# A change to a kernel

A Trainium2 kernel in raw Bass. Each change is traced through the code before it is run; then its result is given, and at the end why.

## The inputs

From the reference program:

~~~python
kernel_name = 'mk_flamingo_gated_d1_seqx_r2_ab2b24'
~~~

The reference program's inputs, by name, type and shape:

~~~text
x: float32 [4, 1024, 512]
ctx_1024: float32 [4, 1024, 512]
mask_BxS2_ik0: int32 [4, 1024]
g_xattn: float32 [1]
g_ffn: float32 [1]
L0_xattn_Wq: float32 [512, 512]
L0_xattn_bq: float32 [512]
L0_xattn_Wk: float32 [512, 512]
L0_xattn_bk: float32 [512]
L0_xattn_Wv: float32 [512, 512]
L0_xattn_bv: float32 [512]
L0_xattn_Wo: float32 [512, 512]
L0_xattn_bo: float32 [512]
L0_ffn_W1: float32 [2048, 512]
L0_ffn_b1: float32 [2048]
L0_ffn_W2: float32 [512, 2048]
L0_ffn_b2: float32 [512]
~~~

## The kernel

This version passes the check below. Parts that the changes do not touch are left out, as marked.

~~~python
from contextlib import ExitStack
import concourse.bass as bass
from concourse import mybir
F32 = mybir.dt.float32
F16 = mybir.dt.float16
BF16 = mybir.dt.bfloat16
I32 = mybir.dt.int32
ALU = mybir.AluOpType
ACT = mybir.ActivationFunctionType
AX = mybir.AxisListType
RMAX = bass.bass_isa.ReduceOp.max
P = 128
B, S, D, H, DK, F = 4, 1024, 512, 16, 32, 2048
TOK = B * S
DC = D // P
FC = F // P
HALF = 512
GH = P // DK
GROUPS = B * H // GH
# ... lines 20 to 29 left out
MAGIC = 12582912.0
def hold(eng, semaphore, value, passed):
    eng.wait_ge(semaphore, value)
    eng.sem_inc(passed, 1)
def ffn_piece(d, b, s):
    return d["W2T"].rearrange("(q c p) e -> q p c e", c=DC, p=P)[b] if s else d["W1T"].rearrange("(q p) f -> q p f", p=P)[b]
def stage_project(nc, d, k):
    with ExitStack() as ctx:
        sb = lambda n, s, t: ctx.enter_context(nc.sbuf_tensor(n, s, t))
        sem = lambda n: ctx.enter_context(nc.semaphore(n))
# ... lines 40 to 47 left out
        stats = sb("ln_stats", [P, 4, 6], F32)
        mv = sb("ln_mean_var", [P, 4, 2], F32)
        std = sb("ln_std", [P, 4], F32)
# ... lines 51 to 62 left out
        tp = [ctx.enter_context(nc.psum_tensor(f"xn_turned{i}", [P, HALF], F32)) for i in range(2)]
        RING = 6
        pj = [ctx.enter_context(nc.psum_tensor(f"proj{i}", [P, HALF], F32)) for i in range(RING)]
        x_loaded, c_loaded, m_loaded, w_loaded = ([sem(f"{n}_loaded{i}") for i in range(2)] for n in ("x", "ctx", "mask", "ffn_w"))
        w_topped = sem("ffn_w_topped")
        stats_done, aggr_done, std_ready, rstd_ready = sem("stats_done"), sem("aggr_done"), sem("std_ready"), sem("rstd_ready")
# ... lines 69 to 71 left out
        projected, evacuated = sem("projected"), sem("evacuated")
        sp_passed, dve_passed, pool_passed = sem("sp_passed"), sem("dve_passed"), sem("pool_passed")
# ... lines 74 to 81 left out
        block = ctx.enter_context(nc.Block())
# ... lines 83 to 92 left out
            def load(b, s, first=False):
                n = 2 * b + s
                if not first:
                    hold(sp, cl_ready, n + 1, sp_passed)
                    sp.dma_start(c_in[:, s], d["ctxT"][b].rearrange("(c p) t -> p c t", p=P)[:, :, s * HALF:(s + 1) * HALF]).then_inc(c_loaded[s], 16)
                    hold(sp, xn_ready, 4 * (n + 1), sp_passed)
                    sp.dma_start(x_in[:, s], d["x"][b].rearrange("(h t p) e -> h p t e", h=2, p=P)[s]).then_inc(x_loaded[s], 16)
                hold(sp, keep_ready, n + 1, sp_passed)
                sp.dma_start(m_in[:, s], d["mask"].rearrange("(b o) t -> b o t", o=1)[b][:, s * HALF:(s + 1) * HALF].to_broadcast([P, HALF])).then_inc(m_loaded[s], 16)
                hold(sp, w_topped, n + 1, sp_passed)
                sp.dma_start(w_raw[:, s] if s == 0 else w_raw[:, s].rearrange("p (c e) -> p c e", e=D), ffn_piece(d, b, s)).then_inc(w_loaded[s], 16)
# ... lines 104 to 245 left out
        def _(act):
# ... lines 247 to 253 left out
            def chunk(b, s, last):
                n = 2 * b + s
                for e in range(4):
                    act.wait_ge(projected, OUT * (n + 2) + e + 1)
                    act.wait_ge(km_ready, 4 * n + e + 1)
                    nc.scalar.activation(kf[:, e], pj[e % RING][:], ACT.Identity, scale=1 / W_UP,
                                         bias=k.bk[:, e:e + 1]).then_inc(evacuated, 1)
# ... lines 261 to 278 left out
                for e in range(4):
                    act.wait_ge(projected, OUT * (n + 2) + 9 + e)
                    act.wait_ge(q_lo, 4 * n + e + 1)
                    nc.scalar.activation(qf[:, e], pj[(8 + e) % RING][:], ACT.Identity, scale=1 / W_UP,
                                         bias=k.bq[:, e:e + 1]).then_inc(evacuated, 1)
# ... lines 284 to 301 left out
        def _(dve):
# ... lines 303 to 328 left out
            def chunk(b, s, last):
                n = 2 * b + s
                dve.wait_ge(keep_ready, n + 3)
                dve.wait_ge(stored[s], 16 * STORES * (b + 1))
                for e in range(4):
                    dve.wait_ge(evacuated, OUT * (n + 1) + e + 1)
                    dve.wait_ge(k_lo, 4 * n + e + 1)
                    nc.vector.tensor_tensor(km[:, e], kf[:, e], keep[:], ALU.mult).then_inc(km_ready, 1)
                    dve.wait_ge(km_ready, 4 * (n + 1) + e + 1)
                    nc.vector.tensor_copy(kh[:, s, e], km[:, e]).then_inc(k_hi, 1)
                    dve.wait_ge(k_hi, 4 * n + e + 1)
                    nc.vector.tensor_tensor(kl[:, s, e], km[:, e], kh[:, s, e], ALU.subtract).then_inc(k_lo, 1)
                for c in range(DC):
                    dve.wait_ge(xh_ready, DC * n + c + 1)
                    nc.vector.tensor_tensor(xl[:, c], tp[c % 2][:], xh[:, c], ALU.subtract).then_inc(xl_ready, 1)
                if not last:
                    layer_norm(b + s, 1 - s)
                dve.wait_ge(w_loaded[s], 16 * (b + 1))
                nc.vector.tensor_reduce(k.w_top[:, s, bass.ds(b, 1)], w_raw[:, s], AX.X, ALU.max, apply_absolute_value=True).then_inc(w_topped, 1)
                for e in range(4):
                    dve.wait_ge(evacuated, OUT * (n + 1) + 9 + e)
                    nc.vector.tensor_copy(qh[:, s, e], qf[:, e]).then_inc(q_hi, 1)
                    dve.wait_ge(q_hi, 4 * n + e + 1)
                    nc.vector.tensor_tensor(ql[:, s, e], qf[:, e], qh[:, s, e], ALU.subtract).then_inc(q_lo, 1)
            def low_weight(i):
                dve.wait_ge(hi_done, i + 1)
                nc.vector.scalar_tensor_tensor(out=k.wl[:, i], in0=raw[:, i], scalar=W_UP, in1=k.wh[:, i],
                                               op0=ALU.mult, op1=ALU.subtract).then_inc(lo_done, 1)
# ... lines 357 to 359 left out
            nc.vector.tensor_reduce(any_kept[:], row_keep, AX.X, ALU.max).then_inc(row_step, 1)
            dve.wait_ge(row_step, 2)
            nc.vector.tensor_scalar(key_rows[:, 0], row_keep, MAX_ROW, any_kept[:, 0:1], ALU.mult, ALU.mult)
            nc.vector.tensor_scalar(row_keep, row_keep, BIAS_K, -BIAS_K, ALU.mult, ALU.add).then_inc(row_step, 1)
            dve.wait_ge(row_step, 3)
            nc.vector.tensor_scalar(key_rows[:, 1], row_keep, any_kept[:, 0:1], None, ALU.mult).then_inc(row_step, 1)
            low_weight(0)
            dve.wait_ge(first_ch_ready, 1)
            nc.vector.tensor_tensor(cl[:, 0], c_in[:, 0], ch[:, 0], ALU.subtract).then_inc(cl_ready, 1)
# ... lines 369 to 374 left out
            nc.vector.tensor_scalar(k.b2[:], k.b2[:], k.gate[:, 1:2], None, ALU.mult)
            nc.vector.tensor_scalar(k.gate_up[:], k.gate[:, 0:1], 1 / W_UP, None, ALU.mult)
            low_weight(3)
            chunks(dve, chunk)
STACK_LOADS = 7 + GH
def load_stacks(sp, d, k, q, ks, t, loaded):
    part = lambda name: d[name].rearrange("t (h p) s -> t p h s", p=DK)[t]
    for i, name in enumerate(("QH", "QH", "QL")):
        sp.dma_start(q[i * DK:(i + 1) * DK], part(name)).then_inc(loaded, 16)
    for i, name in enumerate(("KH", "KL", "KH")):
        sp.dma_start(ks[i * DK:(i + 1) * DK], part(name)).then_inc(loaded, 16)
    sp.dma_start(q[3 * DK:P], k.q_rows[:]).then_inc(loaded, 16)
    for h in range(GH):
# ... lines 388 to 393 stand in the diff
        STEPS = 2 * KP
        SU = STEPS * GH
        MU = GH * S // P
        RING = 3
        NB = 3
        BLOCKS = HALF // DK
        stacks = k.w_int[:].rearrange("p i n -> p (i n)").bitcast(F16).rearrange("p (i h s) -> p i h s", i=4, h=GH)
# ... lines 401 to 403 left out
        prob = k.x2[:, 0:16].rearrange("p (s h j) e -> p s h j e", s=2, h=GH)
        pair = k.x2[:, 16:24].rearrange("p (s h) e -> p s h e", s=2)
        mraw = sb("row_max", [P, MU], F32)
        xt = sb("max_rows", [P, S], F16)
        osum = sb("o_taken_out", [P, HALF], F32)
        sums = sb("sums_turned", [P, BLOCKS, DK], F32)
        some = sb("sum_reciprocal", [P, BLOCKS], F32)
        rec = sb("sum_reciprocal_rows", [P, HALF], F32)
        on = sb("o_norm", [P, HALF], F32)
        oh = sb("o_hi", [P, 2, HALF], F16)
        ol = sb("o_lo", [P, 2, HALF], F16)
# ... lines 415 to 420 stand in the diff
        scores_done, exp_done, pair_done = sem("scores_done"), sem("exp_done"), sem("pair_summed")
        max_scored, max_done = sem("max_scored"), sem("max_done")
        e_ready, x_turned, xt_copied = sem("minus_max_ready"), sem("minus_max_turned"), sem("max_rows_copied")
        pv_done, o_summed, o_taken, sums_taken = sem("pv_done"), sem("o_summed"), sem("o_taken"), sem("sums_taken")
        some_ready, rec_ready = sem("reciprocal_ready"), sem("reciprocal_rows_ready")
        on_ready, oh_ready, ol_ready = sem("o_norm_ready"), sem("o_hi_ready"), sem("o_lo_ready")
        o_stored = [sem(f"o_stored{i}") for i in range(2)]
        block = ctx.enter_context(nc.Block())
# ... lines 429 to 463 left out
        def _(sp):
            def load(t, buf):
                if t >= 2:
                    sp.wait_ge(scores_done, SU * t)
                if t == 0:
                    sp.sem_inc(loaded[0], 16 * STACK_LOADS)
                else:
                    load_stacks(sp, d, k, qs[buf], ks[buf], t, loaded[buf])
                if t >= 2:
                    sp.wait_ge(pv_done, STEPS * (t - 1) + 2)
                sp.dma_start(v[buf][:], d["V"][t]).then_inc(loaded[buf], 16)
            def max_rows(t, buf, x):
                sp.wait_ge(xt_copied, 2 * t + x + 1)
                cols = slice(x * HALF, (x + 1) * HALF)
                for h in range(GH):
                    sp.dma_start(qs[buf][3 * DK:P, h, cols], xt[h * XR:(h + 1) * XR, cols]).then_inc(rows_landed[x], 16)
            def body(t, u, buf, first, prepare):
                if t + 2 < GROUPS:
                    load(t + 2, (buf + 2) % NB)
                max_rows(t, buf, 1)
                if not first:
# ... lines 485 to 490 stand in the diff
                cols = slice(hf * HALF, (hf + 1) * HALF)
                sp.dma_start(d["OH"][t][:, cols], oh[:, hf]).then_inc(o_stored[hf], 16)
                sp.dma_start(d["OL"][t][:, cols], ol[:, hf]).then_inc(o_stored[hf], 16)
            load(0, 0)
            load(1, 1)
            for i in range(2):
                load_x(sp, d, k, 0, i, x_loaded[i])
# ... lines 498 to 505 stand in the diff
                if kind == "S":
                    pe.wait_ge(exp_done, SU * (t + 1) + i + 1)
                elif kind == "M":
                    pe.wait_ge(max_done, MU * (t + 1) + i + 1)
                elif kind == "N":
                    pe.wait_ge(max_done, MU * t + i + 1)
                elif kind == "X":
# ... lines 513 to 515 left out
            def maximum(slot, i, buf):
                h, q = head_and_tile(i)
                for j in range(2):
                    for c in range(0, P, DK):
                        last = nc.tensor.matmul(ring[slot][c:c + DK, j], qs[buf][:, h, q * P + c:q * P + c + DK],
                                                ks[buf][:, h, j * HALF:(j + 1) * HALF], tile_position=(0, c), start=True, stop=True)
                last.then_inc(max_scored, 1)
            def turn(slot, x, t):
                pe.wait_ge(e_ready, 2 * t + x + 1)
                for j in range(4):
                    for c in range(0, P, DK):
                        last = nc.tensor.matmul(ring[slot][c:c + DK, 0, j * P:(j + 1) * P], k.extra[:, 4 * x + j, c:c + DK], k.id16[:],
                                                tile_position=(0, c), start=True, stop=True)
                last.then_inc(x_turned, 1)
            def product(s, part, t, buf):
                hf, kp = divmod(s, KP)
                if part < 2:
                    kt = 2 * kp + part
                    if part == 0:
                        pe.wait_ge(exp_done, SU * (t + 1) + GH * (s + 1))
                        if kp == 0:
                            pe.wait_ge(o_taken, 2 * t + hf)
                    for h in range(GH):
                        last = nc.tensor.matmul(oacc[h * DK:(h + 1) * DK], v[buf][:, kt, h * DK:(h + 1) * DK], prob[:, s % 2, h, part],
                                                tile_position=(0, h * DK), start=(kt == 0), stop=(kt == KT - 1))
                    if kt == KT - 1:
                        last.then_inc(o_summed, 1)
                else:
                    pe.wait_ge(pair_done, SU * t + GH * (s + 1))
                    if kp == 0:
                        pe.wait_ge(sums_taken, 2 * t + hf)
                    for h in range(GH):
                        last = nc.tensor.matmul(dacc[h * DK:(h + 1) * DK], k.ones[:], pair[:, s % 2, h],
                                                tile_position=(0, h * DK), start=(kp == 0), stop=(kp == KP - 1))
                    last.then_inc(pv_done, 1)
            def body(t, u, buf, first, prepare):
                at = 0
                seen = [(kind, i, t - 1) for kind, i in (PREPARE if first else RINGED)[-RING:]]
                for kind, i in FULL:
                    if kind == "V":
                        s, part = i
# ... lines 557 to 567 left out
                    if kind == "S":
                        s, h = divmod(i, GH)
                        hf, kp = divmod(s, KP)
                        if kp == 0 and h == 0:
                            pe.wait_ge(rows_landed[hf], 16 * GH * (t + 2))
                        for j in range(2):
                            kt = 2 * kp + j
                            for c in range(0, P, DK):
                                last = nc.tensor.matmul(ring[slot][c:c + DK, j], ks[buf][:, h, kt * P + c:kt * P + c + DK],
                                                        qs[buf][:, h, hf * HALF:(hf + 1) * HALF], tile_position=(0, c), start=True, stop=True)
                        last.then_inc(scores_done, 1)
# ... lines 579 to 584 left out
                    else:
                        turn(slot, i, t + (kind == "X"))
            pe.sem_inc(pv_done, STEPS + 2)
            pe.sem_inc(scores_done, 2 * SU)
            pe.wait_ge(loaded[0], 16 * LOADS)
            for n, (kind, i) in enumerate(PREPARE):
                if n >= RING:
                    before, j = PREPARE[n - RING]
                    pe.wait_ge(max_done if before == "M" else xt_copied, j + 1)
                if kind == "M":
                    maximum((n + FROM) % RING, i, 0)
                else:
                    turn((n + FROM) % RING, i, 0)
# ... lines 598 to 603 stand in the diff
                for i in range(SU):
# ... lines 605 to 614 stand in the diff
                act.wait_ge(rows_landed[x], 16 * GH * (t + 1))
                act.wait_ge(x_turned, 2 * (t + 1) + x + 1)
                nc.scalar.copy(xt[:, x * HALF:(x + 1) * HALF], ring[slot][:, 0]).then_inc(xt_copied, 1)
            def take_out(hf, t):
                n = 2 * t + hf
                act.wait_ge(on_ready, n + 1)
                act.wait_ge(o_summed, n + 1)
                nc.scalar.copy(osum[:], oacc[:]).then_inc(o_taken, 1)
            def high(hf, t):
                n = 2 * t + hf
                bias = k.bv[:, t:t + 1]
                act.wait_ge(on_ready, n + 2)
                act.wait_ge(o_stored[hf], 32 * (t + 1))
                nc.scalar.activation(oh[:, hf], on[:], ACT.Identity, bias=bias).then_inc(oh_ready, 1)
            def body(t, u, buf, first, prepare):
                at = 0
                for kind, i in FULL:
# ... lines 632 to 635 left out
                    if kind == "S":
                        s, h = divmod(i, GH)
                        if h == 0:
                            act.wait_ge(pv_done, STEPS * (t + 1) + s + 1)
                        act.wait_ge(scores_done, SU * (t + 2) + i + 1)
                        nc.scalar.activation(prob[:, s % 2, h], ring[slot][:], ACT.Exp, scale=SM_SCALE).then_inc(exp_done, 1)
                        if (s, h) == (KP, 3):
                            take_out(0, t)
                        if (s, h) == (0, 3) and not first:
                            take_out(1, t - 1)
                        if (s, h) == (KP + 3, 0):
                            high(0, t)
                        if (s, h) == (3, 0) and not first:
# ... lines 649 to 654 stand in the diff
            for n, (kind, i) in enumerate(PREPARE):
                if kind == "X":
                    copy_rows((n + FROM) % RING, i, 0)
# ... lines 658 to 663 stand in the diff
                half, at = divmod(i, MU // 2)
                dve.wait_ge(max_scored, MU * t + i + 1)
                nc.vector.tensor_reduce(mraw[:, i:i + 1], ring[slot][:], AX.XY, ALU.max).then_inc(max_done, 1)
                if at == MU // 2 - 1:
                    dve.wait_ge(max_done, MU * t + i + 1)
                    dve.wait_ge(x_turned, 2 * t + half + 1)
                    tiles = slice(half * KT // 2, (half + 1) * KT // 2)
                    ex = k.extra[:].rearrange("p q (h r) -> p h r q", r=XR)
                    nc.vector.tensor_scalar(ex[:, :, 0, tiles], mraw[:, half * MU // 2:(half + 1) * MU // 2].rearrange("p (h q) -> p h q", h=GH),
                                            -1 / MAX_ROW, None, ALU.mult).then_inc(e_ready, 1)
            def sums_out(hf, t):
                n = 2 * t + hf
                dve.wait_ge(pv_done, STEPS + 2 + STEPS * t + (hf + 1) * KP)
                nc.vector.transpose(sums[:].rearrange("p b j -> p (b j)"), dacc[:]).then_inc(sums_taken, 1)
            def invert(hf, t):
                n = 2 * t + hf
                dve.wait_ge(sums_taken, n + 1)
                nc.vector.reciprocal(some[:], sums[:, :, 0]).then_inc(some_ready, 1)
# ... lines 682 to 684 left out
            def normalize(hf, t):
                n = 2 * t + hf
                dve.wait_ge(rec_ready, n + 1)
                dve.wait_ge(o_taken, n + 1)
                dve.wait_ge(oh_ready, n)
                nc.vector.tensor_tensor(on[:], osum[:], rec[:], ALU.mult).then_inc(on_ready, 1)
            def low(hf, t):
                n = 2 * t + hf
                bias = k.bv[:, t:t + 1]
                dve.wait_ge(oh_ready, n + 1)
                nc.vector.scalar_tensor_tensor(out=ol[:, hf], in0=on[:], scalar=bias, in1=oh[:, hf],
                                               op0=ALU.add, op1=ALU.subtract).then_inc(ol_ready, 1)
            AFTER = {(1, 0): sums_out, (2, 0): invert, (2, 2): normalize, (3, 2): low}
            def body(t, u, buf, first, prepare):
                at = 0
                for s in range(STEPS):
                    m = 0
                    for kind, i in units(s):
# ... lines 703 to 712 left out
                                maximum(slot, i, t + 1)
                            m += kind in "MN"
                        if kind in "MN" and (s % KP, m - 1) in AFTER:
                            piece = AFTER[s % KP, m - 1]
                            if s >= KP:
# ... lines 718 to 723 stand in the diff
                dve.sem_inc(o_stored[hf], 32)
            for n, (kind, i) in enumerate(PREPARE):
                if kind == "M":
                    maximum((n + FROM) % RING, i, 0)
# ... lines 728 to 886 stand in the diff
        sem = lambda n: ctx.enter_context(nc.semaphore(n))
        TILES, TC = TOK // P, TOK // S
        PER = TILES // TC
        UNITS = TC * FC
        NG, NX, NQ = 8, 8, 2
        xs = sb("x_scaled", [P, NX, D], F32)
        xq = sb("xq", [P, NQ, D], BF16)
        xqT = sb("xqT", [P, 2, DC, S], BF16)
        g = sb("gelu", [P, NG, S], F32)
        coef = sb("scale_shift", [P, 2, TILES], F32)
        par = Params(nc, ctx, "x")
        RING = 4
        ring = [ctx.enter_context(nc.psum_tensor(f"hid{i}", [P, 2, HALF], F32)) for i in range(RING)]
# ... lines 900 to 906 left out
        block = ctx.enter_context(nc.Block())
# ... lines 908 to 919 left out
        def _(sp):
            for u in range(STORED):
                sp.wait_ge(gelu_done, u + 1)
                sp.dma_start(d["G"][u // FC][u % FC], gelu(u)).then_inc(stored[u % NG], 16)
            for i in range(NG):
                sp.wait_ge(stored[i], 16 * STORED // NG)
        @block.gpsimd
        def _(pool):
            def bias(c):
                x2 = k.x2[:, 4 * c:4 * (c + 1)]
                nc.gpsimd.tensor_tensor(x2, x2, k.b2[:].rearrange("p (o e) -> p o e", o=1).to_broadcast([P, 4, D]), ALU.add)
            def scale(i):
# ... lines 932 to 935 left out
                nc.gpsimd.tensor_scalar(xs[:, i % NX], k.x2[:, i], coef[:, 0, i:i + 1], coef[:, 1, i:i + 1],
                                        ALU.mult, ALU.add).then_inc(scaled, 1)
# ... lines 938 to 957 left out
        def _(dve):
            par.params(nc, dve, k, k.top2, k.w_scale[:, 0:1], turned, spread)
            nc.vector.tensor_scalar(coef[:, 0], k.rstd2[:], par.inv, None, ALU.mult).then_inc(coef_ready, 1)
            nc.vector.tensor_scalar(coef[:, 1], k.shift2[:], par.inv, None, ALU.mult).then_inc(coef_ready, 1)
            for i in range(PER):
                dve.wait_ge(odd_scaled if i % 2 else first_scaled, i // 2 + 1)
                nc.vector.tensor_scalar(xs[:, i], xs[:, i], par.hi, MAGIC, ALU.min, ALU.add).then_inc(first_rounded, 1)
                dve.wait_ge(first_rounded, i + 1)
                if i >= NQ:
                    dve.wait_ge(xq_turned, i - NQ + 1)
                nc.vector.tensor_scalar(xq[:, i % NQ], xs[:, i], -MAGIC, par.lo, ALU.add, ALU.max).then_inc(first_quantized, 1)
            for r, (first, n) in enumerate(RUNS):
                dve.wait_ge(gelu_done, first + n)
                run = g[:, first % NG:first % NG + n] if first < STORED else k.kept[:, first - STORED:first - STORED + n]
                run = run.rearrange("p n t -> p (n t)")
                nc.vector.tensor_reduce(k.toph[:, r, 0:1], run, AX.X, ALU.max)
                nc.vector.tensor_reduce(k.toph[:, r, 1:2], run, AX.X, ALU.min, negate=True).then_inc(top_step, 1)
        @block.tensor
        def _(pe):
            par.across(nc, pe, k, turned, spread)
            for n, (kind, i) in enumerate(FLOW):
# ... lines 979 to 982 left out
                if kind == "T":
# ... lines 984 to 987 left out
                    for c in range(DC):
                        last = nc.tensor.transpose(out[:, 0].bitcast(BF16)[:, c * P:(c + 1) * P], xq[:, i % NQ, c * P:(c + 1) * P], k.idb[:])
# ... lines 990 to 994 left out
                for j in range(2):
                    for c in range(DC):
                        last = nc.tensor.matmul(out[:, j], k.w_int[:, 0, c * F + m * P:c * F + (m + 1) * P],
# ... lines 998 to 1001 left out
        def _(act):
            def scale(i):
                nc.scalar.activation(xs[:, i], k.x2[:, i], ACT.Identity, scale=coef[:, 0, i:i + 1],
                                     bias=coef[:, 1, i:i + 1]).then_inc(first_scaled, 1)
# ... lines 1006 to 1014 left out
            for n, (kind, i) in enumerate(FLOW):
# ... lines 1016 to 1032 left out
                nc.scalar.activation(gelu(i), src[:].rearrange("p j t -> p (j t)"), ACT.Gelu,
                                     bias=k.b1[:, i % FC:i % FC + 1], scale=par.both).then_inc(gelu_done, 1)
class Params:
    def __init__(self, nc, ctx, name):
        sb = lambda n, s: ctx.enter_context(nc.sbuf_tensor(f"{name}_{n}", s, F32))
        self.top, self.all, self.par = sb("top", [P, 2]), sb("top_all", [P, 2]), sb("par", [P, 8])
        self.diag = ctx.enter_context(nc.sbuf_tensor(f"{name}_top_diagonal", [2, 2], F32))
        self.column = ctx.enter_context(nc.sbuf_tensor(f"{name}_top_column", [2, 1], F32))
        self.top_ready = ctx.enter_context(nc.semaphore(f"{name}_top_ready"))
        self.top_turned = ctx.enter_context(nc.semaphore(f"{name}_top_turned"))
        self.diag_ready = ctx.enter_context(nc.semaphore(f"{name}_top_diagonal_ready"))
        self.all_ready = ctx.enter_context(nc.semaphore(f"{name}_top_all_ready"))
        self.step = ctx.enter_context(nc.semaphore(f"{name}_params_step"))
        self.scale, self.inv, self.zp, self.lo, self.hi, self.both = (self.par[:, i:i + 1] for i in range(6))
# ... lines 1047 to 1074 left out
def stage_down(nc, d, k):
    with ExitStack() as ctx:
        sb = lambda n, s, t: ctx.enter_context(nc.sbuf_tensor(n, s, t))
        sem = lambda n: ctx.enter_context(nc.semaphore(n))
        CH = 2 * B
        Q = 4
        NQ = FC // Q
# ... lines 1082 to 1087 left out
        banks = [ctx.enter_context(nc.psum_tensor(f"down{i}", [P, D], F32)) for i in range(8)]
# ... lines 1089 to 1103 left out
        block = ctx.enter_context(nc.Block())
        @block.sync
        def _(sp):
            for at, (n, q) in enumerate(LOADED):
                if at >= NG:
                    sp.wait_ge(quantized, ORDER.index(LOADED[at - NG]) + 1)
                sp.dma_start(g[:, at % NG], d["G"][n // 2].rearrange("m p t -> p m t")[:, q * Q:(q + 1) * Q, (n % 2) * HALF:(n % 2 + 1) * HALF]).then_inc(g_in[at % NG], 16)
            n = CHUNKS[-1]
            for t in range(4):
                sp.wait_ge(y_ready, 4 * (CH - 1) + t + 1)
                sp.dma_start(d["out"][n // 2].rearrange("(h t p) e -> h t p e", h=2, p=P)[n % 2][t], k.x2[:, 4 * n + t]).then_inc(last_stored, 16)
            sp.wait_ge(last_stored, 16 * 4)
        @block.gpsimd
        def _(pool):
            for c, n in enumerate(CHUNKS[:-1]):
                pool.wait_ge(y_ready, 4 * (c + 1))
                pool.dma_start(d["out"][n // 2].rearrange("(h t p) e -> h p t e", h=2, p=P)[n % 2], k.x2[:, 4 * n:4 * (n + 1)]).then_inc(y_stored, 16)
            pool.wait_ge(y_stored, 16 * (CH - 1))
        @block.vector
        def _(dve):
# ... lines 1124 to 1131 left out
            def round_off(i):
                src, _ = piece(i)
# ... lines 1134 to 1156 left out
        def _(act):
            for i in range(PIECES):
                c, q = i // NQ, ORDER[i][1]
                act.wait_ge(rounded, i + 1)
                if c >= 2:
                    act.wait_ge(multiplied, c - 1)
                nc.scalar.activation(hq[:, c % 2, q * Q:(q + 1) * Q], piece(i)[0], ACT.Identity,
                                     bias=k.minus_magic[:, 0:1]).then_inc(quantized, 1)
        @block.tensor
        def _(pe):
            par.across(nc, pe, k, turned, spread)
            for c in range(CH):
                for i in range(FC):
                    m = ORDER[NQ * c + i // Q][1] * Q + i % Q
                    if i % Q == 0:
                        pe.wait_ge(quantized, NQ * c + i // Q + 1)
                    if i == 0 and c >= 2:
                        pe.wait_ge(y_ready, 4 * (c - 1))
                    for t in range(4):
                        last = nc.tensor.matmul(banks[4 * (c % 2) + t][:], hq[:, c % 2, m, t * P:(t + 1) * P],
                                                k.w_int[:, 1, m * D:(m + 1) * D], start=(i == 0), stop=(i == FC - 1))
                last.then_inc(multiplied, 1)
def build(nc, d):
# ... lines 1180 to 1182 left out
    with ExitStack() as ctx:
        sb = lambda n, s, t: ctx.enter_context(nc.sbuf_tensor(n, s, t))
        k.gate, k.gate_up = sb("gates", [P, 2], F32), sb("gate_up", [P, 1], F32)
# ... lines 1186 to 1189 left out
        k.eps = sb("eps", [P, 1], F32)
        k.w_scale = sb("w_scale", [P, 2], F32)
        k.magic, k.minus_magic = sb("magic", [P, 1], F32), sb("minus_magic", [P, 1], F32)
        k.w_top = sb("w_piece_max", [P, 2, B], F32)
        k.top2 = sb("xn2_extrema", [P, TOK // P, 2], F32)
        k.rstd2, k.shift2 = sb("ln2_rstd", [P, TOK // P], F32), sb("ln2_shift", [P, TOK // P], F32)
        k.x2 = sb("x2", [P, TOK // P, D], F32)
        k.w_int = sb("ffn_w_int", [P, 2, DC * F], BF16)
        with ExitStack() as attention:
            sa = lambda n, s, t: attention.enter_context(nc.sbuf_tensor(n, s, t))
            k.wh, k.wl = sa("w_hi", [P, 4, DC, D], F16), sa("w_lo", [P, 4, DC, D], F16)
            k.ch, k.cl = sa("ctxT_hi", [P, 2, DC, HALF], F16), sa("ctxT_lo", [P, 2, DC, HALF], F16)
            k.xb = [t[:].rearrange("p s c t -> p (s c t)").bitcast(F32).rearrange("p (t e) -> p t e", e=D) for t in (k.ch, k.cl)]
            with ExitStack() as inner:
                si = lambda n, s, t: inner.enter_context(nc.sbuf_tensor(n, s, t))
                k.bq, k.bk, k.bv = si("bq_cols", [P, DC], F32), si("bk_cols", [P, DC], F32), si("bv_cols", [P, GROUPS], F32)
                k.id16 = si("identity_f16", [P, P], F16)
                k.ones = si("ones", [P, DK], F32)
                k.x_in, k.c_in = (k.x2[:, 8 * i:8 * (i + 1)].rearrange("p (s t) e -> p s t e", s=2) for i in range(2))
                k.qs0, k.ks0 = (k.x2[:, 24 + 4 * i:28 + 4 * i].rearrange("p t e -> p (t e)").bitcast(F16).rearrange("p (h s) -> p h s", h=GH)
                                for i in range(2))
                k.q_rows = si("query_row_consts", [XR, GH, S], F16)
# ... lines 1212 to 1218 stand in the diff
        stage_down(nc, d, k)
_SCRATCH = {"QH": ((GROUPS, P, S), F16), "QL": ((GROUPS, P, S), F16), "KH": ((GROUPS, P, S), F16), "KL": ((GROUPS, P, S), F16),
            "V": ((GROUPS, P, KT, P), F32), "key_rows": ((GROUPS, XR, S), F16), "OH": ((GROUPS, P, S), F16),
            "OL": ((GROUPS, P, S), F16), "G": ((TOK // S, FC, P, S), F32)}
def kernel(**inputs):
    import numpy as np
# ... lines 1225 to 1245 left out
~~~

## The check

Each version is built for the chip and then run in the instruction-level simulator with its race detector on. The run must end, and the outputs must be finite and agree with the reference within bounds. A version can fail by a data race, a semaphore race, a deadlock, NaN or inf, wrong values, a read of memory that it has not written, or a refusal by the build. The simulator fills memory that was never written with NaN and refuses most reads of bytes that still belong to an earlier tile.

## Change 1, to the kernel above

~~~diff
--- before.py
+++ after.py
@@ -388,6 +388,7 @@
         sp.dma_start(ks[3 * DK:P, h], d["key_rows"][t]).then_inc(loaded, 16)
 def stage_attend(nc, d, k):
     with ExitStack() as ctx:
+        out = OutputBuffers(nc, ctx, k)
         sb = lambda n, s, t: ctx.enter_context(nc.sbuf_tensor(n, s, t))
         sem = lambda n: ctx.enter_context(nc.semaphore(n))
         KP = KT // 2
@@ -415,6 +416,7 @@
         ring = [ctx.enter_context(nc.psum_tensor(f"ring{i}", [P, 2, HALF], F32)) for i in range(RING)]
         oacc = ctx.enter_context(nc.psum_tensor("o_acc", [P, HALF], F32))
         dacc = ctx.enter_context(nc.psum_tensor("sum_acc", [P, HALF], F32))
+        banks = [r[:, j] for r in ring for j in range(2)] + [oacc[:], dacc[:]]
         loaded = [sem(f"group_loaded{i}") for i in range(NB)]
         rows_landed = [sem(f"max_rows_landed{i}") for i in range(2)]
         x_loaded = [sem(f"x_ahead_loaded{i}") for i in range(2)]
@@ -485,6 +487,10 @@
                     store(t - 1, 1)
                 if prepare:
                     max_rows(t + 1, (buf + 1) % NB, 0)
+                else:
+                    for s in range(2):
+                        sp.wait_ge(o_stored[s], 32 * (GROUPS // B + 1))
+                        out.load_o(sp, d, 0, s)
                 store(t, 0)
             def store(t, hf):
                 sp.wait_ge(ol_ready, 2 * t + hf + 1)
@@ -498,8 +504,7 @@
             max_rows(0, 0, 0)
             steps(sp, body)
             store(GROUPS - 1, 1)
-            for hf in range(2):
-                sp.wait_ge(o_stored[hf], 32 * (GROUPS + 1))
+            out.sync(nc, sp, d, k, o_stored)
         @block.tensor
         def _(pe):
             def after(kind, i, t):
@@ -598,6 +603,8 @@
             steps(pe, body)
             for part in range(3):
                 product(STEPS - 1, part, GROUPS - 1, (GROUPS - 1) % NB)
+            pe.wait_ge(exp_done, SU * (GROUPS + 1))
+            out.tensor(nc, pe, k, banks, {6: (o_taken, 2 * GROUPS), 7: (sums_taken, 2 * GROUPS)})
         @block.gpsimd
         def _(pool):
             def body(t, u, buf, first, prepare):
@@ -605,10 +612,12 @@
                     s, h = divmod(i, GH)
                     pool.wait_ge(exp_done, SU * (t + 1) + i + 1)
                     nc.gpsimd.tensor_tensor(pair[:, s % 2, h], prob[:, s % 2, h, 0], prob[:, s % 2, h, 1], ALU.add).then_inc(pair_done, 1)
+            out.weight_maximum(nc, pool)
             for i in range(2):
                 pool.wait_ge(x_loaded[i], 16)
                 add_output_bias(nc, k, i)
             steps(pool, body)
+            out.gpsimd(nc, pool, k)
         @block.scalar
         def _(act):
             def copy_rows(slot, x, t):
@@ -649,6 +658,8 @@
                             high(1, t - 1)
                     elif kind in "XY":
                         copy_rows(slot, i, t + (kind == "X"))
+            for s in range(2):
+                out.load_w(act, d, 0, s)
             act.sem_inc(exp_done, SU)
             for x in range(2):
                 act.sem_inc(rows_landed[x], 16 * GH)
@@ -658,6 +669,7 @@
             steps(act, body)
             take_out(1, GROUPS - 1)
             high(1, GROUPS - 1)
+            out.scalar(nc, act, d, k)
         @block.vector
         def _(dve):
             def maximum(slot, i, t):
@@ -718,6 +730,7 @@
                                 piece(0, t)
                             elif not first:
                                 piece(1, t - 1)
+            nc.vector.tensor_reduce(out.w_max[:], k.w_top[:], AX.X, ALU.max).then_inc(out.w_max_ready, 1)
             dve.sem_inc(x_turned, 2)
             dve.sem_inc(on_ready, 1)
             for hf in range(2):
@@ -728,159 +741,142 @@
             steps(dve, body)
             for piece in (sums_out, invert, normalize, low):
                 piece(1, GROUPS - 1)
+            out.vector(nc, dve, k, banks)
 def load_x(eng, d, k, b, s, loaded):
     eng.dma_start(k.xb[s], d["x"][b].rearrange("(h t p) e -> h p t e", h=2, p=P)[s]).then_inc(loaded, 16)
 def add_output_bias(nc, k, s):
     return nc.gpsimd.tensor_tensor(k.xb[s], k.xb[s], k.bo[:].rearrange("p (o e) -> p o e", o=1).to_broadcast([P, 4, D]), ALU.add)
-def stage_output(nc, d, k):
-    with ExitStack() as ctx:
+class OutputBuffers:
+    def __init__(self, nc, ctx, k):
         sb = lambda n, s, t: ctx.enter_context(nc.sbuf_tensor(n, s, t))
         sem = lambda n: ctx.enter_context(nc.semaphore(n))
         TILES = TOK // P
-        oh = sb("o_hi_in", [P, 2, GH, HALF], F16)
-        ol = sb("o_lo_in", [P, 2, GH, HALF], F16)
-        w = sb("ffn_w_in", [P, 2, F], F32)
-        w_max, w_all, w_inv = sb("w_max", [P, 2], F32), sb("w_max_all", [P, 2], F32), sb("w_inverse", [P, 2], F32)
-        stats = sb("ln2_stats", [P, 4, 6], F32)
-        mv = sb("ln2_mean_var", [P, TILES, 2], F32)
-        ext = sb("x2_row_extrema", [P, 2, TILES], F32)
-        std = sb("ln2_std", [P, TILES], F32)
-        spare = sb("table_spare", [P, 1], F32)
-        banks = [ctx.enter_context(nc.psum_tensor(f"out_proj{i}", [P, D], F32)) for i in range(8)]
-        o_in, x_loaded, w_loaded = ([sem(f"{n}{i}") for i in range(2)] for n in ("o_loaded", "x_again_loaded", "ffn_w_loaded"))
-        xb_ready, projected, x2_ready, x2_topped = sem("x_bias_ready"), sem("out_projected"), sem("x2_ready"), sem("x2_topped")
-        sp_passed, act_passed = sem("sp_passed"), sem("act_passed")
-        stats_done, aggr_done, std_ready = sem("stats2_done"), sem("aggr2_done"), sem("std2_ready")
-        w_max_ready, w_all_ready, w_step = sem("w_max_ready"), sem("w_max_all_ready"), sem("w_scale_step")
-        w_inv_ready, w_clipped, w_rounded, w_done = sem("w_inverse_ready"), sem("w_clipped"), sem("w_rounded"), sem("w_integers_ready")
-        end_step = sem("ln2_step")
-        block = ctx.enter_context(nc.Block())
-        @block.sync
-        def _(sp):
-            def load_o(b, s):
+        self.oh, self.ol = k.wh[:, 0:GH // 2], k.wl[:, 0:GH // 2]
+        self.w = sb("ffn_w_in", [P, 2, F], F32)
+        self.w_max, self.w_all, self.w_inv = sb("w_max", [P, 2], F32), sb("w_max_all", [P, 2], F32), sb("w_inverse", [P, 2], F32)
+        self.stats = sb("ln2_stats", [P, 4, 6], F32)
+        self.mv = sb("ln2_mean_var", [P, TILES, 2], F32)
+        self.ext = sb("x2_row_extrema", [P, 2, TILES], F32)
+        self.std = sb("ln2_std", [P, TILES], F32)
+        self.spare = sb("table_spare", [P, 1], F32)
+        self.o_in, self.x_loaded, self.w_loaded = ([sem(f"{n}{i}") for i in range(2)] for n in ("o_loaded", "x_again_loaded", "ffn_w_loaded"))
+        self.xb_ready, self.projected, self.x2_ready, self.x2_topped = sem("x_bias_ready"), sem("out_projected"), sem("x2_ready"), sem("x2_topped")
+        self.stats_done, self.aggr_done, self.std_ready = sem("stats2_done"), sem("aggr2_done"), sem("std2_ready")
+        self.w_max_ready, self.w_all_ready, self.w_step = sem("w_max_ready"), sem("w_max_all_ready"), sem("w_scale_step")
+        self.w_inv_ready, self.w_clipped, self.w_rounded, self.w_done = sem("w_inverse_ready"), sem("w_clipped"), sem("w_rounded"), sem("w_integers_ready")
+        self.end_step = sem("ln2_step")
+    def load_o(self, sp, d, b, s):
+        cols = slice(s * HALF, (s + 1) * HALF)
+        groups = lambda name: d[name].rearrange("(b g) p t -> b p g t", g=GH)[b]
+        sp.dma_start(self.oh[:, s], groups("OH")[:, :, cols]).then_inc(self.o_in[s], 16)
+        sp.dma_start(self.ol[:, s], groups("OL")[:, :, cols]).then_inc(self.o_in[s], 16)
+    def load_w(self, act, d, b, s):
+        w = self.w[:, s] if s == 0 else self.w[:, s].rearrange("p (c e) -> p c e", e=D)
+        act.dma_start(w, ffn_piece(d, b, s)).then_inc(self.w_loaded[s], 16)
+    def sync(self, nc, sp, d, k, o_stored):
+        for b in range(1, B):
+            for s in range(2):
                 n = 2 * b + s
-                cols = slice(s * HALF, (s + 1) * HALF)
-                groups = lambda name: d[name].rearrange("(b g) p t -> b p g t", g=GH)[b]
-                hold(sp, projected, 4 * (n + 1), sp_passed)
-                sp.dma_start(oh[:, s], groups("OH")[:, :, cols]).then_inc(o_in[s], 16)
-                sp.dma_start(ol[:, s], groups("OL")[:, :, cols]).then_inc(o_in[s], 16)
+                sp.wait_ge(o_stored[s], 32 * (GROUPS // B * (b + 1) + 1))
+                sp.wait_ge(self.projected, 4 * (n - 1))
+                self.load_o(sp, d, b, s)
+                sp.wait_ge(self.x2_ready, 4 * (n + 1))
+                load_x(sp, d, k, b, s, self.x_loaded[s])
+    def weight_maximum(self, nc, pool):
+        pool.wait_ge(self.w_max_ready, 1)
+        nc.gpsimd.partition_all_reduce(self.w_all[:], self.w_max[:], P, bass.bass_isa.ReduceOp.max).then_inc(self.w_all_ready, 1)
+    def gpsimd(self, nc, pool, k):
+        def clip_w(b, s):
+            pool.wait_ge(self.w_rounded, 2 * b + s + 1)
+            nc.gpsimd.tensor_scalar(self.w[:, s], self.w[:, s], MAGIC + 127.0, MAGIC - 127.0, ALU.min, ALU.max).then_inc(self.w_clipped, 1)
+        pool.sem_inc(self.xb_ready, 2)
+        for b in range(B - 1):
             for s in range(2):
-                load_o(0, s)
-            with sp.Fori(0, B - 1) as b:
-                for s in range(2):
-                    load_o(b + 1, s)
-                    hold(sp, x2_ready, 4 * (2 * b + s + 3), sp_passed)
-                    load_x(sp, d, k, b + 1, s, x_loaded[s])
-        @block.gpsimd
-        def _(pool):
-            pool.wait_ge(w_max_ready, 1)
-            nc.gpsimd.partition_all_reduce(w_all[:], w_max[:], P, bass.bass_isa.ReduceOp.max).then_inc(w_all_ready, 1)
-            def clip_w(b, s):
-                pool.wait_ge(w_rounded, 2 * b + s + 1)
-                nc.gpsimd.tensor_scalar(w[:, s], w[:, s], MAGIC + 127.0, MAGIC - 127.0, ALU.min, ALU.max).then_inc(w_clipped, 1)
-            pool.sem_inc(xb_ready, 2)
-            for b in range(B - 1):
-                for s in range(2):
-                    clip_w(b, s)
-                    pool.wait_ge(x_loaded[s], 16 * (b + 1))
-                    add_output_bias(nc, k, s).then_inc(xb_ready, 1)
+                clip_w(b, s)
+                pool.wait_ge(self.x_loaded[s], 16 * (b + 1))
+                add_output_bias(nc, k, s).then_inc(self.xb_ready, 1)
+        for s in range(2):
+            clip_w(B - 1, s)
+    def tensor(self, nc, pe, k, banks, free):
+        pe.sem_inc(self.projected, 8)
+        for b in range(B):
             for s in range(2):
-                clip_w(B - 1, s)
-        @block.tensor
-        def _(pe):
-            pe.sem_inc(projected, 8)
-            with pe.Fori(0, B) as b:
-                for s in range(2):
-                    n = 2 * b + s
-                    pe.wait_ge(o_in[s], 32 * (b + 1))
-                    for t in range(4):
-                        pe.wait_ge(x2_ready, 4 * n + t + 1)
-                        for g in range(GH):
-                            a, al = oh[:, s, g, t * P:(t + 1) * P], ol[:, s, g, t * P:(t + 1) * P]
-                            for part, (l, r) in enumerate(((a, k.wh), (a, k.wl), (al, k.wh))):
-                                last = nc.tensor.matmul(banks[4 * s + t][:], l, r[:, 3, g], start=(g == 0 and part == 0),
-                                                        stop=(g == GH - 1 and part == 2))
-                        last.then_inc(projected, 1)
-        @block.scalar
-        def _(act):
-            out = k.w_int[:].rearrange("p i (b n) -> p i b n", b=B)
-            def load(b, s):
-                act.dma_start(w[:, s] if s == 0 else w[:, s].rearrange("p (c e) -> p c e", e=D), ffn_piece(d, b, s)).then_inc(w_loaded[s], 16)
-            def quarter(b, more):
-                for s in range(2):
-                    act.wait_ge(w_loaded[s], 16 * (b + 1))
-                    nc.scalar.activation(w[:, s], w[:, s], ACT.Identity, scale=w_inv[:, s:s + 1], bias=k.magic[:, 0:1]).then_inc(w_rounded, 1)
-                for s in range(2):
-                    act.wait_ge(w_clipped, 2 * b + s + 1)
-                    nc.scalar.activation(out[:, s, bass.ds(b, 1)].rearrange("p b n -> p (b n)"), w[:, s], ACT.Identity,
-                                         bias=k.minus_magic[:, 0:1]).then_inc(w_done, 1)
-                    if more:
-                        hold(act, w_done, 2 * b + s + 1, act_passed)
-                        load(b + 1, s)
-            act.wait_ge(o_in[0], 32)
+                n = 2 * b + s
+                pe.wait_ge(self.o_in[s], 32 * (b + 1))
+                for t in range(4):
+                    pe.wait_ge(self.x2_ready, 4 * n + t + 1)
+                    if b == 0 and 4 * s + t in free:
+                        pe.wait_ge(*free[4 * s + t])
+                    for g in range(GH):
+                        a, al = self.oh[:, s, g, t * P:(t + 1) * P], self.ol[:, s, g, t * P:(t + 1) * P]
+                        for part, (l, r) in enumerate(((a, k.wh), (a, k.wl), (al, k.wh))):
+                            last = nc.tensor.matmul(banks[4 * s + t], l, r[:, 3, g], start=(g == 0 and part == 0),
+                                                    stop=(g == GH - 1 and part == 2))
+                    last.then_inc(self.projected, 1)
+    def scalar(self, nc, act, d, k):
+        out = k.w_int[:].rearrange("p i (b n) -> p i b n", b=B)
+        nc.scalar.activation(self.spare[:], k.eps[:], ACT.Sqrt)
+        act.wait_ge(self.w_inv_ready, 1)
+        for b in range(B):
             for s in range(2):
-                load(0, s)
-            nc.scalar.activation(spare[:], k.eps[:], ACT.Sqrt)
-            act.wait_ge(w_inv_ready, 1)
-            with act.Fori(0, B - 1) as b:
-                quarter(b, True)
-            quarter(B - 1, False)
-            act.wait_ge(aggr_done, TILES)
-            nc.scalar.activation(std[:], mv[:, :, 1], ACT.Sqrt, bias=k.eps[:, 0:1]).then_inc(std_ready, 1)
-            nc.scalar.activation(spare[:], k.eps[:], ACT.Gelu)
-        @block.vector
-        def _(dve):
-            nc.vector.tensor_reduce(w_max[:], k.w_top[:], AX.X, ALU.max).then_inc(w_max_ready, 1)
-            dve.sem_inc(x2_ready, 8)
-            dve.wait_ge(w_all_ready, 1)
-            nc.vector.tensor_scalar(k.w_scale[:], w_all[:], 1 / 127.0, 1e-8, ALU.mult, ALU.max).then_inc(w_step, 1)
-            dve.wait_ge(w_step, 1)
-            nc.vector.reciprocal(w_inv[:], k.w_scale[:]).then_inc(w_inv_ready, 1)
-            for b in range(B):
-                for s in range(2):
-                    n = 2 * b + s
-                    dve.wait_ge(xb_ready, n + 1)
-                    chunk = lambda a, m: a.rearrange("p b (t m) -> p (b t) m", m=m)
-                    x2 = chunk(k.x2[:].rearrange("p (b h t) e -> p b (h t e)", h=2, t=4)[:, bass.ds(b, 1), s * 4 * D:(s + 1) * 4 * D], D)
-                    mvs = chunk(mv[:].rearrange("p (b h t) m -> p b (h t m)", h=2, t=4)[:, bass.ds(b, 1), 8 * s:8 * (s + 1)], 2)
-                    rows = ext[:].rearrange("p m (b n) -> p m b n", b=B)
-                    def residual(t):
-                        dve.wait_ge(projected, 4 * (n + 2) + t + 1)
-                        nc.vector.scalar_tensor_tensor(out=x2[:, t], in0=banks[4 * s + t][:], scalar=k.gate_up[:, 0:1],
-                                                       in1=k.xb[s][:, t], op0=ALU.mult, op1=ALU.add).then_inc(x2_ready, 1)
-                    def statistics(t):
-                        dve.wait_ge(x2_ready, 4 * (n + 2) + t + 1)
-                        if t == 0 and n > 0:
-                            dve.wait_ge(aggr_done, 4 * n)
-                        nc.vector.bn_stats(stats[:, t], x2[:, t]).then_inc(stats_done, 1)
-                    def extrema(t, many):
-                        for m, op in enumerate((ALU.max, ALU.min)):
-                            nc.vector.tensor_reduce(rows[:, m, bass.ds(b, 1), 4 * s + t:4 * s + t + many].rearrange("p b t -> p (b t)"),
-                                                    x2[:, t:t + many], AX.X, op, negate=(m == 1)).then_inc(x2_topped, 1)
-                    if n < 2 * B - 1:
-                        for t in range(4):
-                            residual(t)
-                        for t in range(4):
-                            statistics(t)
-                        extrema(0, 4)
-                    else:
-                        for t in range(4):
-                            residual(t)
-                            statistics(t)
-                            extrema(t, 1)
-                    dve.wait_ge(stats_done, 4 * (n + 1))
-                    for t in range(4):
-                        nc.vector.bn_aggr(mvs[:, t], stats[:, t]).then_inc(aggr_done, 1)
-            dve.wait_ge(std_ready, 1)
-            nc.vector.reciprocal(k.rstd2[:], std[:]).then_inc(end_step, 1)
-            dve.wait_ge(end_step, 1)
-            nc.vector.scalar_tensor_tensor(out=k.shift2[:], in0=mv[:, :, 0], scalar=-1.0, in1=k.rstd2[:], op0=ALU.mult, op1=ALU.mult).then_inc(end_step, 1)
-            dve.wait_ge(x2_topped, 2 * (2 * B - 1) + 8)
-            for m in range(2):
-                nc.vector.tensor_tensor(ext[:, m], ext[:, m], k.rstd2[:], ALU.mult).then_inc(end_step, 1)
-            dve.wait_ge(end_step, 4)
-            for m, op in enumerate((ALU.add, ALU.subtract)):
-                nc.vector.tensor_tensor(k.top2[:, :, m], ext[:, m], k.shift2[:], op)
+                act.wait_ge(self.w_loaded[s], 16 * (b + 1))
+                nc.scalar.activation(self.w[:, s], self.w[:, s], ACT.Identity, scale=self.w_inv[:, s:s + 1], bias=k.magic[:, 0:1]).then_inc(self.w_rounded, 1)
+            for s in range(2):
+                act.wait_ge(self.w_clipped, 2 * b + s + 1)
+                nc.scalar.activation(out[:, s, b], self.w[:, s], ACT.Identity, bias=k.minus_magic[:, 0:1]).then_inc(self.w_done, 1)
+                if b + 1 < B:
+                    act.wait_ge(self.w_done, 2 * b + s + 1)
+                    self.load_w(act, d, b + 1, s)
+        act.wait_ge(self.aggr_done, TOK // P)
+        nc.scalar.activation(self.std[:], self.mv[:, :, 1], ACT.Sqrt, bias=k.eps[:, 0:1]).then_inc(self.std_ready, 1)
+        nc.scalar.activation(self.spare[:], k.eps[:], ACT.Gelu)
+    def vector(self, nc, dve, k, banks):
+        stats, mv, ext, std = self.stats, self.mv, self.ext, self.std
+        dve.sem_inc(self.x2_ready, 8)
+        dve.wait_ge(self.w_all_ready, 1)
+        nc.vector.tensor_scalar(k.w_scale[:], self.w_all[:], 1 / 127.0, 1e-8, ALU.mult, ALU.max).then_inc(self.w_step, 1)
+        dve.wait_ge(self.w_step, 1)
+        nc.vector.reciprocal(self.w_inv[:], k.w_scale[:]).then_inc(self.w_inv_ready, 1)
+        for n in range(2 * B):
+            s = n % 2
+            dve.wait_ge(self.xb_ready, n + 1)
+            def residual(t):
+                dve.wait_ge(self.projected, 4 * (n + 2) + t + 1)
+                nc.vector.scalar_tensor_tensor(out=k.x2[:, 4 * n + t], in0=banks[4 * s + t], scalar=k.gate_up[:, 0:1],
+                                               in1=k.xb[s][:, t], op0=ALU.mult, op1=ALU.add).then_inc(self.x2_ready, 1)
+            def statistics(t):
+                dve.wait_ge(self.x2_ready, 4 * (n + 2) + t + 1)
+                if t == 0 and n > 0:
+                    dve.wait_ge(self.aggr_done, 4 * n)
+                nc.vector.bn_stats(stats[:, t], k.x2[:, 4 * n + t]).then_inc(self.stats_done, 1)
+            def extrema(t, many):
+                for m, op in enumerate((ALU.max, ALU.min)):
+                    nc.vector.tensor_reduce(ext[:, m, 4 * n + t:4 * n + t + many], k.x2[:, 4 * n + t:4 * n + t + many], AX.X, op,
+                                            negate=(m == 1)).then_inc(self.x2_topped, 1)
+            if n < 2 * B - 1:
+                for t in range(4):
+                    residual(t)
+                for t in range(4):
+                    statistics(t)
+                extrema(0, 4)
+            else:
+                for t in range(4):
+                    residual(t)
+                    statistics(t)
+                    extrema(t, 1)
+            dve.wait_ge(self.stats_done, 4 * (n + 1))
+            for t in range(4):
+                nc.vector.bn_aggr(mv[:, 4 * n + t], stats[:, t]).then_inc(self.aggr_done, 1)
+        dve.wait_ge(self.std_ready, 1)
+        nc.vector.reciprocal(k.rstd2[:], std[:]).then_inc(self.end_step, 1)
+        dve.wait_ge(self.end_step, 1)
+        nc.vector.scalar_tensor_tensor(out=k.shift2[:], in0=mv[:, :, 0], scalar=-1.0, in1=k.rstd2[:], op0=ALU.mult, op1=ALU.mult).then_inc(self.end_step, 1)
+        dve.wait_ge(self.x2_topped, 2 * (2 * B - 1) + 8)
+        for m in range(2):
+            nc.vector.tensor_tensor(ext[:, m], ext[:, m], k.rstd2[:], ALU.mult).then_inc(self.end_step, 1)
+        dve.wait_ge(self.end_step, 4)
+        for m, op in enumerate((ALU.add, ALU.subtract)):
+            nc.vector.tensor_tensor(k.top2[:, :, m], ext[:, m], k.shift2[:], op)
 def stage_up(nc, d, k):
     with ExitStack() as ctx:
         sb = lambda n, s, t: ctx.enter_context(nc.sbuf_tensor(n, s, t))
@@ -1212,7 +1208,6 @@
                 k.extra = si("minus_max_cols", [P, KT, GH * XR], F16)
                 stage_project(nc, d, k)
                 stage_attend(nc, d, k)
-            stage_output(nc, d, k)
         k.kept = sb("gelu_kept", [P, KEPT, S], F32)
         k.toph = sb("gelu_extrema", [P, TOPS, 2], F32)
         stage_up(nc, d, k)
~~~

### Trace

**Step 1. Hunks in order.**
- `stage_attend` creates `out = OutputBuffers(...)`: new SBUF tensors and semaphores.
- `banks` lists the six ring halves, then `oacc` and `dacc`: eight PSUM banks.
- SP, last body: waits on `o_stored[s]`, then `out.load_o(sp, d, 0, s)`.
- SP, end: the two full `o_stored` waits go and `out.sync` comes in.
- PE, end: waits `exp_done`, then runs `out.tensor` with a `free` map for banks 6 and 7.
- Pool: `weight_maximum` at the start, `out.gpsimd` at the end.
- ACT: `load_w(…, 0, s)` at the start, `out.scalar` at the end.
- DVE: the `w_max` reduce at the start, `out.vector` at the end.
- The class: `oh` and `ol` become `k.wh[:, 0:2]` and `k.wl[:, 0:2]`. The loops are unrolled, and `hold` with its passed semaphores becomes a plain `wait_ge`.
- The `stage_output` call is removed from `build`.

**Step 2. Space.** Do the new tensors fit beside the attention buffers?
- `x2` 65536, `w_int` 32768, `wh`/`wl` 32768 and `ch`/`cl` 16384 make 147456 bytes.
- `q_rows` is 8192. The other inner tensors are about 2.5 KiB, and biases and small tensors about 5.5 KiB.
- The visible attention tensors are about 14.5 KiB. Three V buffers of 4096 bytes, if separately allocated, add 12 KiB.
- The new part is `w` 16384 plus about 770 bytes.

The estimate is near 208 thousand bytes against about 212,800 (the SBUF page of the Trainium skill: 224 KiB less 16 KiB, about 208 KiB). Lines 401 to 403 and several allocations are left out, so an exact total cannot be formed. Nothing printed exceeds the limit.

**Step 3. Shapes of the aliases.** `wh` is `[P, 4, DC, D]`, so `wh[:, 0:2]` is `[P, 2, 4, 512]`, which matches the old `[P, 2, GH, HALF]`. The matmul reads weights through `r[:, 3, g]`, outside slots 0 and 1. Projection used those slots in an earlier block. Whether the left-out V definition also uses them is not visible.

**Step 4. PSUM reuse.** Is a bank overwritten before its last reader?
- Before `out.tensor`, PE waits `exp_done >= SU * 17`. With the initial `SU`, that covers all 16 groups' exponentials.
- Bank 6 waits `o_taken >= 32`, and bank 7 waits `sums_taken >= 32`. Each gets two increments per group, 32 in all.
- `x2_ready` starts at 8. PE asks for `4n + t + 1`: chunk 0 asks 1 to 4, chunk 2 asks 9 to 12, so chunk 2 waits for the DVE reads of chunk 0.

These counts hold.

**Step 5. x2 and w_int.** `k.x2[:, 0:24]` held `prob` and `pair`, and tiles 24 to 31 held `qs0`/`ks0`. DVE writes tile 0 after `projected >= 9`, which follows all of PE's attention matmuls in PE order (the TensorE page says matmuls complete in program order). PE's last products had waited on `pair_done`, so Pool's reads are finished too. ACT writes `w_int` after `w_inv_ready`, which DVE raises after `sums_out(1, 15)` saw the final `pv_done`. No conflict here.

**Step 6. Startup chain.** DVE issues the `w_max` reduce before its first wait. Pool waits `w_max_ready >= 1`, reduces, and raises `w_all_ready`. DVE reads `w_all` only in `out.vector`, behind that semaphore. No cycle forms. `load_w` at ACT's start fills a fresh `w`, whose first reader waits `w_loaded[s] >= 16`.

**Step 7. DRAM side of load_o.** `o_stored[s]` starts at 32 and each group adds 32.
- Batch 0 waits 32·5 = 160, groups 0 to 3.
- Batch 1 waits 32·9 = 288.
- Batch 3 waits 32·17 = 544, which includes group 15 and replaces the removed final waits.

`high` waits `o_stored[hf] >= 32 * (t + 1)` before each next group, so the stores of different groups cannot mix in the count. Each read follows its writes.

**Step 8. SBUF side of load_o.** Does the wait in `sync` free the half being overwritten? The lines are `sp.wait_ge(self.projected, 4 * (n - 1))` and `pe.sem_inc(self.projected, 8)`, then one increment per tile.
- After chunk c, `projected` is 8 + 4(c + 1).
- For n = 2, the load overwrites `oh[:, 0]` and `ol[:, 0]`, which chunk 0 reads. Chunk 0 is done at 12. The wait asks 4·1 = 4, and PE's opening increment of 8 passes it before any output matmul.
- For n = 3, chunk 1 is done at 16. The wait asks 8.
- For n = 4, 20 is needed and 12 is asked.
- For n = 7, 32 is needed and 24 is asked.

Each threshold is short by 8. The removed code asked `4 * (n + 1)`: 12 for n = 2. DVE's `4 * (n + 2) + t + 1` also presumes the start at 8.

**Step 9. Can another wait close it?** For n = 2, SP has passed the last `store(GROUPS - 1, 1)`, then `o_stored[0] >= 288`, then `projected >= 4`. Neither semaphore says anything about chunk 0's reads. `sp.wait_ge(self.x2_ready, 4 * (n + 1))`, 12 for n = 2, would imply chunk 0's completion, but it stands after `self.load_o`. For n = 3 the preceding `x2_ready >= 12` covers only chunk 0, while the bytes being replaced belong to chunk 1. Nothing orders the DMA with PE's reads of the same half.

**Step 10. The same pair against load 0.** SP never waits on `o_in[0]` between `load_o(…, 0, 0)` and `load_o(…, 1, 0)`. Only PE waits `o_in[0] >= 32`, after its increment of 8. So two DMAs write `wh[:, 0]` unordered; the DMA page states that two DMAs through the same engine are not ordered. The `o_in[0]` increments can also mix under PE's wait of 32, a semaphore race. The memory conflict arises when the second DMA begins writing, before its completion increments.

**Step 11. Remaining places.** `load_x` waits 4(n + 1), equal to 8 + 4(n − 1), so chunk n−2's use of `xb[s]` is over. `load_w` follows `w_done >= 2b + s + 1`, the last reader of `w[:, s]`. `aggr_done` reaches 32 before `std`. The Pool clip follows `w_rounded`.

**Step 12. Weighing.** The short `projected` threshold leaves the batch 1 load of `oh`/`ol` unordered with chunk 0's matmuls and with the batch 0 load, on every schedule. The mixed `o_in` count is the same fault seen through the semaphore, and is likely met later. Wrong values are possible but would come after the detector. The forecast is a data race on `k.wh[:, 0]`/`k.wl[:, 0]`.

Verdict before the run: it fails with a data race (chance of passing: 4 in 100).

### Result

The version failed with a data race.

~~~text
RaceCondition: Single-core race (core 0)
WRITE(w_hi) without proper synchronization with prior op READ(w_hi) which is PE instruction #11522, but this WRITE is only synchronized with PE instructions through #11520. The current op is SDMA packets on HWDGE queue of SP (qSPDynamicHW) engines 0,1,2,3,4,5,6,7,8,9,10,11,12,13,14,15 (#490 on engine 0).
Prior Instruction I-13863 :  PE Matmult out=[dt.float32@ring0_set:[[1024, 128], [1, 512]]] in=[dt.float16@w_lo_set+6144:[[8192, 128], [1, 512]], dt.float16@w_hi_set:[[8192, 128], [1, 128]]] start_tensor_calc=False stop_tensor_calc=False tile_size=(128, 128) tile_position=(0, 0) 
Current Instruction I-2127 :  SP DMACopy wait:S[out_projected]>=4 out=[dt.float16@w_hi_set:[[8192, 128], [512, 4], [1, 512]]] in=[dt.float16@scratch_OH_set+524288:[[1024, 128], [131072, 4], [1, 512]]] queue=qSPDynamicHW mode=Copy oob_is_err=True cce_op=AluOpType.bypass single_packet=False ant_dge_precooked=True  update:S[o_loaded0]+=16
~~~

## Trying a fix

Steps 8 and 9 found this fault. The message's `S[out_projected]>=4` is `4 * (n - 1)` at n = 2, already met by `sem_inc(self.projected, 8)`. The SP DMACopy I-2127 writes `w_hi` slot 0 without being ordered after the PE matmul I-13863, #11522, which reads it; the write is synchronized with PE only through #11520.

~~~diff
--- before.py
+++ after.py
@@ -779,5 +779,5 @@
                 n = 2 * b + s
                 sp.wait_ge(o_stored[s], 32 * (GROUPS // B * (b + 1) + 1))
-                sp.wait_ge(self.projected, 4 * (n - 1))
+                sp.wait_ge(self.projected, 4 * (n + 1))
                 self.load_o(sp, d, b, s)
                 sp.wait_ge(self.x2_ready, 4 * (n + 1))
~~~

The wait now asks 12 at n = 2, which is 8 plus the four tiles of chunk 0, and 32 at n = 7, where chunk 5 is done. PE has then passed `o_in[s]`, so the earlier DMAs and their increments are ordered too. No cycle forms: chunk n - 2 needs nothing that load n supplies. No space changes. The remaining risk is a race later in the merged stage that this early stop hid; the other printed counts hold. Chance of passing: 87 in 100.

The patched version passed the check.

The run confirms that the higher threshold passes the whole check, with no later race hidden behind the first; the patched version was not run on a chip. The patch cures the fault: each load waits for the chunk that last read its half, and for no more. It gives up no valid overlap and keeps the merged stage. The other printed thresholds need no mending.

## Why change 1 failed

An overwrite must be ordered after the last read of the bytes; where a semaphore wait gives that order, its threshold must count the semaphore's starting value and an increment that covers that read. The rule comes from the code and the message. Before the change, `hold(sp, projected, 4 * (n + 1), sp_passed)` gave that order: chunk n−2 ends at 8 + 4(n−1) = 4(n+1).

A chip could be harmed: no wait holds the DMA back until chunk 0 is done, so chunk 0 can multiply batch 1 data.

The trace in hindsight. The forecast of a data race was right. Step 8 decided it, and its values for n = 2, 3, 4 and 7 hold when recounted.

Step 9 rightly placed the `x2_ready` wait after the load. Step 10's second fault, two unordered loads and mixed `o_in` counts, is absent from the patched version: `projected >= 12` requires chunk 0, which waited `o_in[0] >= 32`.

Step 2's space sum and step 3's doubt over V rested on left-out lines. The failing run shows that the kernel built, and the pass of the patched version settles both for the simulator.

To carry over. When a load loop guarded by a semaphore is rewritten with a new index, recompute the threshold at its first trip from the semaphore's initial increment plus the increments of the last reader of the buffer being overwritten. A guard placed after the load does not count.
